# Rotated 3x3 grouped convolution plus focused linear attention with a depthwise term

A Trainium2 kernel in Tile, and a series of changes to it. Each change is traced through the code, then its result is given.

For each image the kernel takes group statistics, builds rotated 3x3 weights in the generator `prepare`, convolves four units of 16 image rows with TensorE, and then runs focused linear attention with a depthwise term over the convolved image. The stages of neighbouring images are interleaved: key steps of image b advance `prepare` for image b + 1, and attention steps of image b carry the convolution of image b + 1 and the statistics of image b + 2. Matmul outputs live in five `ps` banks, two `psk` banks and one `pss` bank; ScalarE and VectorE copy them out, GpSimd takes products and powers, and `nc.sync` carries the DMAs. Tile orders reads and writes by access history and hands each tag's slots on at a tile's first write. The main loop stands in `with tc.manual_schedule():`, so its instructions keep the written order.

## The inputs

The reference program's inputs, by name, type and shape:

~~~text
x: float32 [16, 256, 64, 64]
L0_conv_base_kernel: float32 [8, 32, 32, 3, 3]
L0_conv_ap_w1: float32 [64, 256]
L0_conv_ap_b1: float32 [64]
L0_conv_ap_w2: float32 [8, 64]
L0_conv_ap_b2: float32 [8]
L0_conv_meta_w1: float32 [64, 256]
L0_conv_meta_b1: float32 [64]
L0_conv_meta_w2: float32 [256, 64]
L0_conv_meta_b2: float32 [256]
L1_conv_Wq: float32 [256, 256]
L1_conv_bq: float32 [256]
L1_conv_Wkv: float32 [512, 256]
L1_conv_bkv: float32 [512]
L1_conv_Wproj: float32 [256, 256]
L1_conv_bproj: float32 [256]
L1_conv_dwc_w: float32 [32, 1, 5, 5]
L1_conv_dwc_b: float32 [32]
L1_conv_scale_param: float32 [1, 1, 256]
~~~

## The kernel

This version passes the check below.

~~~python
import math
from contextlib import ExitStack
import concourse.bass as bass
import concourse.tile as tile
from concourse import mybir
from concourse.bass import ts
from concourse._compat import with_exitstack
F32 = mybir.dt.float32
AF = mybir.ActivationFunctionType
ALU = mybir.AluOpType
AX = mybir.AxisListType
PSUM = bass.MemoryType.PSUM
P = 128
C = 256
H = W = 64
N = H * W
HID = 64
NH, HD = 8, 32
CH = 512
NCH = N // CH
NT = N // P
ROWS = CH // W
LATE, LEAD = 3, 3
UNITS, SECOND = {3: 1, 7: 2, 11: 3}, 9
STATS = {3: (0, 1), 5: (2,), 7: (3, 4), 9: (5, 6), 11: (7,)}
CROWS = CH + 2 * W
BR, BC = 8, 4
NR, NJ = H // BR, W // BC
KR, KC = BR + 4, BC + 4
KS = KC + 1
KP = KR * KS - 1
NV = 6
EPS_GN = 1e-5
EPS = 1e-6
KB = HD * 9
KW = 2 * KB + 2 * P
K_ID, K_G8, K_GM, K_CG, K_SG, K_SEL, K_END = 0, 128, 256, 260, 278, 296, 424
@with_exitstack
def conv_attention(ctx: ExitStack, tc: tile.TileContext, x, consts, kw, b1, w2, b2, b2r,
                   wkv, wq, brow, srow, wp, bp, dwb, band, out):
    nc = tc.nc
    B = x.shape[0]
    def pool(name, bufs, **kw):
        return ctx.enter_context(tc.tile_pool(name=name, bufs=bufs, **kw))
    cp = pool("const", 1)
    xp = pool("xin", 12)
    fmp = pool("fm", 1)
    wsp = pool("ws", 1)
    rp = pool("rows", 2)
    op = pool("outs", 2)
    sp = pool("stats", 2)
    rotp = pool("rot", 1)
    wtp = pool("wt", 1)
    dcp = pool("scratch1", 1, space=bass.MemoryType.DRAM)
    ps = pool("ps", 5, space=PSUM)
    psk = pool("psk", 1, space=PSUM)
    pss = pool("pss", 1, space=PSUM)
    def const(name, shape, src=None):
        t = cp.tile(shape, F32, tag=name, name=name)
        if src is not None:
            nc.sync.dma_start(t, src)
        return t
    def bank(name):
        return ps.tile([P, CH], F32, tag="bank", name=name)
    def halves(a):
        return a.rearrange("(t p) n -> p t n", p=P)
    state = {}
    def load_stats(b, i):
        if i == 0:
            state[b] = {"x": {}, "k": {}, "xs": {},
                        "st": sp.tile([P, 2, NCH, 6], F32, tag="st0", name=f"st0_{b}", bufs=1)}
            if b > 1:
                state[b]["xw"] = wsp.tile([P, 2, CH], F32, tag="wkv", name=f"xs_{b}")
        if b > 1:
            xt = state[b]["xw"]
            for t in range(2):
                nc.sync.dma_start(xt[:, t, :], x[b, ts(t, P), ts(i, CH)])
        else:
            xt = xp.tile([P, 2, CH], F32, tag="x", name=f"xs_{b}_{i}")
            nc.sync.dma_start(xt, halves(x[b])[:, :, ts(i, CH)])
        state[b]["xs"][i] = xt
    def take_stats(b, i):
        xt = state[b]["xs"].pop(i)
        for t in range(2):
            nc.vector.bn_stats(state[b]["st"][:, t, i, :], xt[:, t, :])
    for i in range(NCH):
        load_stats(0, i)
        take_stats(0, i)
    ct = const("consts", [P, K_END], consts)
    ident = ct[:, K_ID:K_ID + P]
    g8 = ct[:, K_G8:K_G8 + P]
    gmask = ct[:, K_GM:K_GM + 4]
    cgrid = ct[:, K_CG:K_CG + 18]
    sgrid = ct[:, K_SG:K_SG + 18]
    sel = ct[:, K_SEL:K_SEL + P]
    b1_t = const("b1", [HID, 2], b1)
    w2_t = const("w2", [HID, 2 * C], w2)
    b2_t = const("b2", [P, 2], b2)
    b2r_t = const("b2r", [P, 2, HD], b2r)
    mhalf = const("mhalf", [P, 2])
    nc.gpsimd.memset(mhalf, -0.5)
    phalf = const("phalf", [P, 2])
    nc.gpsimd.memset(phalf, 0.5)
    pi2 = const("pi2", [P, 1])
    nc.gpsimd.memset(pi2, math.pi / 2)
    xbuf = [const("xr", [P, 4, CROWS])]
    xbuf.append(fmp.tile([P, 16, C], F32, tag="fm", name="xr_first").rearrange("p T n -> p (T n)")
                [:, 0:4 * CROWS].rearrange("p (g n) -> p g n", g=4))
    def rows_of(b, u):
        return xbuf[u % 2 if b == 0 else 0]
    vbuf = []
    for n in range(NV):
        v = const(f"v{n}", [P, 2, HD + 1, NH])
        nc.gpsimd.memset(v[:, :, HD, :], 1.0)
        vbuf.append(v)
    def gn_coefs(st, b, which):
        mv = sp.tile([P, 2, 2], F32, tag="mv", name=f"mv{which}_{b}")
        for t in range(2):
            nc.vector.bn_aggr(mv[:, t, :], st[:, t])
        yield
        mean, var = mv[:, :, 0], mv[:, :, 1]
        co = sp.tile([P, 5, 2], F32, tag=f"co{which}", name=f"co{which}_{b}")
        a, pooled, d, v, m = (co[:, k, :] for k in range(5))
        pm = pss.tile([P, 2], F32, tag="small", name=f"pm{which}_{b}")
        nc.tensor.matmul(pm, lhsT=g8, rhs=mean, start=True, stop=True)
        nc.vector.tensor_copy(m, pm)
        nc.vector.tensor_sub(d, mean, m)
        nc.vector.tensor_mul(v, d, d)
        nc.vector.tensor_add(v, v, var)
        yield
        pv = pss.tile([P, 2], F32, tag="small", name=f"pv{which}_{b}")
        nc.tensor.matmul(pv, lhsT=g8, rhs=v, start=True, stop=True)
        vs = sp.tile([P, 2], F32, tag="vs", name=f"vs{which}_{b}")
        nc.vector.tensor_scalar(vs, pv, EPS_GN, None, ALU.add)
        nc.gpsimd.tensor_tensor(a, vs, mhalf, ALU.pow)
        yield
        if which == 0:
            nc.vector.tensor_mul(pooled, d, a)
        return a, pooled, m
    def load_kernels(b):
        state[b]["kw"] = xp.tile([P, KW], F32, tag="x", name=f"kw_{b}")
        nc.sync.dma_start(state[b]["kw"], kw)
    def prepare(b):
        a, pooled, mean = yield from gn_coefs(state[b]["st"], b, 0)
        kw_t = state[b]["kw"]
        w1_t = kw_t[:, 2 * KB:KW].rearrange("p (t n) -> p t n", t=2)
        gm = rotp.tile([P, 2, 4], F32, tag="gm", name=f"gm_{b}")
        for t in range(2):
            nc.vector.tensor_scalar(gm[:, t, :], gmask, mean[:, t:t + 1], None, ALU.mult)
        yield
        ph = pss.tile([HID, 2], F32, tag="small", name=f"ph_{b}")
        for k in range(2):
            for t in range(2):
                nc.tensor.matmul(ph[:, k:k + 1], lhsT=w1_t[:, t, ts(k, HID)], rhs=pooled[:, t:t + 1],
                                 start=t == 0, stop=t == 1)
        h = sp.tile([HID, 2], F32, tag="h", name=f"h_{b}")
        nc.vector.tensor_add(h, ph, b1_t)
        nc.vector.tensor_scalar(h, h, 0.0, None, ALU.max)
        yield
        pa = pss.tile([P, 2 + 2 * HD], F32, tag="small", name=f"pa_{b}")
        for k in range(2):
            nc.tensor.matmul(pa[:, k:k + 1], lhsT=w2_t[:, ts(k, P)], rhs=h[:, 0:1], start=True, stop=True)
        pmod = pa[:, 2:].rearrange("p (t o) -> p t o", t=2)
        for t in range(2):
            for j in range(4):
                nc.tensor.matmul(pmod[ts(j, HD), t, :], lhsT=h[:, 1:2].to_broadcast([HID, HD]),
                                 rhs=w2_t[:, C + HD * (4 * t + j):C + HD * (4 * t + j + 1)], start=True, stop=True,
                                 tile_position=(0, HD * j))
        z = sp.tile([P, 2], F32, tag="z", name=f"z_{b}")
        nc.vector.tensor_add(z, pa[:, 0:2], b2_t)
        mod = rotp.tile([P, 2, HD], F32, tag="mod", name=f"mod_{b}")
        nc.vector.tensor_add(mod, pmod, b2r_t)
        nc.scalar.activation(mod, mod, AF.Tanh, scale=0.5)
        cs = sp.tile([P, 3, 2], F32, tag="cs", name=f"cs_{b}")
        nc.scalar.activation(cs[:, 2, :], z, AF.Tanh)
        nc.scalar.activation(cs[:, 0, :], cs[:, 2, :], AF.Sin, bias=pi2, scale=math.pi / 4)
        nc.scalar.activation(cs[:, 1, :], cs[:, 2, :], AF.Sin, scale=math.pi / 4)
        yield
        edge = wtp.tile([P, NH], F32, tag="edge", name=f"edge_{b}")
        pe = pss.tile([P, NH], F32, tag="small", name=f"pedge_{b}")
        nc.tensor.matmul(pe, lhsT=sel, rhs=gm.rearrange("p t j -> p (t j)"), start=True, stop=True)
        nc.vector.tensor_copy(edge, pe)
        state[b]["edge"] = edge
        nc.vector.tensor_scalar(mod, mod, 0.5, 0.5, ALU.mult, ALU.add)
        yield
        wt = wtp.tile([P, 4, 9, HD], F32, tag="wt", name=f"wt_{b}")
        shift = wtp.tile([P, 2, 4], F32, tag="shift", name=f"shift_{b}")
        state[b]["wt"], state[b]["shift"] = wt, shift
        mixes, bases, rots, sums = [], [], [], []
        def weights(t):
            u = rotp.tile([P, 18], F32, tag="u", name=f"u_{b}_{t}")
            nc.vector.tensor_scalar(u, cgrid, cs[:, 0, t:t + 1], None, ALU.mult)
            nc.vector.scalar_tensor_tensor(u, sgrid, cs[:, 1, t:t + 1], u, ALU.mult, ALU.add)
            hat = rotp.tile([P, 3, 18], F32, tag="hat", name=f"hat_{b}_{t}")
            nc.vector.tensor_scalar(hat[:, 0, :], u, -1.0, 0.0, ALU.mult, ALU.max)
            nc.vector.tensor_scalar(hat[:, 2, :], u, 0.0, None, ALU.max)
            nc.vector.tensor_add(u, hat[:, 0, :], hat[:, 2, :])
            nc.vector.tensor_scalar(hat[:, 1, :], u, -1.0, 1.0, ALU.mult, ALU.add)
            yield
            mix = rotp.tile([P, 9, 9], F32, tag="mix", name=f"mix_{b}_{t}", bufs=2)
            hx = hat[:, :, 0:9].rearrange("p k n -> p n k")
            hy = hat[:, :, 9:18].rearrange("p k n -> p n k")
            nc.vector.tensor_scalar(hat[:, :, 9:18], hat[:, :, 9:18], a[:, t:t + 1], None, ALU.mult)
            nc.vector.tensor_mul(
                mix.rearrange("p n (y x) -> p n y x", y=3),
                hy.unsqueeze(3).to_broadcast([P, 9, 3, 3]),
                hx.unsqueeze(2).to_broadcast([P, 9, 3, 3]),
            )
            base = kw_t[:, ts(t, KB)].rearrange("p (o q) -> p o q", q=9)
            nc.gpsimd.tensor_mul(base, base, mod[:, t].unsqueeze(2).to_broadcast([P, HD, 9]))
            rots.append(rotp.tile([P, 9, HD], F32, tag="rotw", name=f"rot_{b}_{t}", bufs=2))
            mixes.append(mix)
            bases.append(base)
        def products(t, n):
            tmp = xp.tile([P, 3, HD, 9], F32, tag="x", name=f"rtmp_{b}_{t}_{n}")
            nc.gpsimd.tensor_mul(
                tmp,
                mixes[t][:, 3 * n:3 * n + 3, :].unsqueeze(2).to_broadcast([P, 3, HD, 9]),
                bases[t].unsqueeze(1).to_broadcast([P, 3, HD, 9]),
            )
            return tmp
        def reduce(t, n, tmp):
            nc.vector.tensor_reduce(rots[t][:, 3 * n:3 * n + 3], tmp, AX.X, ALU.add)
        def finish(t):
            rs = rotp.tile([P, 3, HD], F32, tag="rsum", name=f"rsum_{b}_{t}")
            nc.vector.tensor_reduce(rs, rots[t].rearrange("p (r x) o -> p x o r", x=3), AX.X, ALU.add)
            sums.append(rs)
            nc.vector.tensor_add(rots[t][:, 4], rots[t][:, 4], sel[:, 0:HD])
        def spread(t, js):
            for j in js:
                for q in (t, 2 + t):
                    nc.scalar.copy(wt[ts(q, HD), j], rots[t][ts(j, HD)])
        def shifts(t):
            pb = pss.tile([P, 3], F32, tag="small", name=f"pbias_{b}_{t}")
            for j in range(4):
                for dx in range(3):
                    nc.tensor.matmul(pb[ts(j, HD), dx:dx + 1], lhsT=sums[t][:, dx, :], rhs=gm[:, t, j:j + 1],
                                     start=True, stop=True, tile_position=(0, HD * j))
            nc.vector.tensor_copy(shift[:, t, 0:3], pb)
            nc.vector.tensor_reduce(shift[:, t, 3:4], shift[:, t, 0:3], AX.X, ALU.add)
            nc.vector.tensor_scalar(shift[:, t, 3:4], shift[:, t, 3:4], -1.0, None, ALU.mult)
        yield from weights(0)
        yield
        for t in range(2):
            for n in range(3):
                tmp = products(t, n)
                if n == 0 and t == 1:
                    spread(0, (2, 3))
                if n == 1 and t == 1:
                    shifts(0)
                yield
                reduce(t, n, tmp)
                if n == 0 and t == 0:
                    yield from weights(1)
                if n == 2:
                    finish(t)
                    yield
                    spread(t, (0, 1))
                    if t == 0:
                        continue
                    yield
                    spread(1, (2, 3))
                    shifts(1)
                else:
                    yield
    def load_rows(b, u):
        for q in range(4):
            i, t = 2 * u + q // 2, q % 2
            src = x[b, ts(t, P)].rearrange("(g c) n -> c g n", g=4)
            lo, hi = CH * i - W, CH * (i + 1) + W
            d = rows_of(b, u)[ts(q, HD)]
            mean = state[b]["edge"][ts(q, HD), ts(t, 4)].unsqueeze(2).to_broadcast([HD, 4, W])
            if lo < 0:
                nc.gpsimd.tensor_copy(d[:, :, 0:W], mean)
                nc.sync.dma_start(d[:, :, W:CROWS], src[:, :, 0:hi])
            elif hi > N:
                nc.gpsimd.tensor_copy(d[:, :, CROWS - W:CROWS], mean)
                nc.sync.dma_start(d[:, :, 0:CROWS - W], src[:, :, lo:N])
            else:
                nc.sync.dma_start(d, src[:, :, lo:hi])
    def convolve(b, u):
        wt = state[b]["wt"]
        g = rows_of(b, u).rearrange("p g (r w) -> p g r w", w=W)
        pcs = state[b]["pc"] = [bank(f"pc_{b}_{u}_{q}") for q in range(4)]
        order = (4, 3, 5, 1, 0, 2, 7, 6, 8)
        with tc.manual_schedule(engines={mybir.EngineType.PE}):
            for k in order:
                r, dx = divmod(k, 3)
                to, of = max(0, 1 - dx), max(0, dx - 1)
                n = W - abs(dx - 1)
                for j in range(4):
                    for q in range(4):
                        nc.tensor.matmul(
                            pcs[q].rearrange("p (r w) -> p r w", w=W)[ts(j, HD), :, to:to + n],
                            lhsT=wt[ts(q, HD), j, k, :],
                            rhs=g[ts(q, HD), j, r:r + ROWS, of:of + n],
                            start=k == order[0], stop=k == order[-1],
                            tile_position=(HD * q, HD * j),
                        )
    def evict(b, u, q):
        i, t = 2 * u + q // 2, q % 2
        if t == 0:
            state[b]["x"][i] = xp.tile([P, 2, CH], F32, tag="x", name=f"x_{b}_{i}")
        nc.scalar.activation(state[b]["x"][i][:, t, :], state[b]["pc"][q], AF.Identity,
                             bias=state[b]["shift"][:, t, 3:4])
    def settle(b, u, q):
        i, t = 2 * u + q // 2, q % 2
        if u == 0 and q == 0:
            state[b]["st1"] = sp.tile([P, 2, NCH, 6], F32, tag="st1", name=f"st1_{b}")
        xt, shift = state[b]["x"][i], state[b]["shift"]
        e = xt[:, t, :].rearrange("p (r w) -> p r w", w=W)[:, :, 0:W:W - 1]
        nc.vector.tensor_add(e, e, shift[:, t, 0:3:2].unsqueeze(1).to_broadcast([P, ROWS, 2]))
        nc.vector.bn_stats(state[b]["st1"][:, t, i, :], xt[:, t, :])
    load_kernels(0)
    for _ in prepare(0):
        pass
    for u in range(2):
        load_rows(0, u)
    wp_t = const("wp", [P, 2, C], halves(wp))
    bp_t = const("bp", [P, 2], bp)
    dwb_t = const("dwb", [P, 2], dwb)
    band_t = const("band", [KP, HD, BR * BC], band)
    eps_t = const("eps", [P, C])
    wscr = dcp.tile([P, 2, 3 * C], F32, tag="wraw", name="wraw")
    bscr = dcp.tile([1, 3 * C], F32, tag="braw", name="braw")
    wl = {}
    for name, src, bsrc in (("kv", wkv, brow[C:3 * C]), ("q", wq, brow[0:C])):
        n = src.shape[1]
        w = xp.tile([P, 2, n], F32, tag="x", name=f"wl{name}")
        nc.sync.dma_start(w, halves(src))
        br = rp.tile([1, n], F32, tag="r0", name=f"bl{name}", bufs=5)
        nc.sync.dma_start(br, bsrc.unsqueeze(0))
        wl[name] = (w, br)
    inv_t, sa, se, su = (
        wsp.tile([P, C], F32, tag=k, name=f"soft{n}") for n, k in enumerate(("wkv", "wq", "bkv", "bq"))
    )
    sw = rp.tile([P, C], F32, tag="r1", name="soft4")
    nc.sync.dma_start(inv_t, srow.partition_broadcast(P))
    nc.scalar.activation(sa, inv_t, AF.Abs)
    nc.scalar.activation(se, sa, AF.Exp, scale=-1.0)
    nc.vector.tensor_scalar(su, se, 1.0, None, ALU.add)
    nc.scalar.activation(sa, su, AF.Ln)
    nc.vector.tensor_scalar(su, su, -1.0, None, ALU.add)
    nc.vector.tensor_scalar(sw, su, 1e-30, None, ALU.max)
    nc.vector.reciprocal(sw, sw)
    nc.vector.tensor_mul(sa, sa, sw)
    nc.vector.tensor_scalar(su, su, 0.0, None, ALU.is_equal)
    nc.vector.tensor_add(sa, sa, su)
    nc.vector.tensor_mul(sa, sa, se)
    nc.vector.tensor_scalar(inv_t, inv_t, 0.0, None, ALU.max)
    nc.vector.tensor_add(inv_t, inv_t, sa)
    nc.vector.reciprocal(inv_t, inv_t)
    nc.vector.tensor_scalar(eps_t, inv_t, EPS, None, ALU.mult)
    for (w, br), lo in zip(wl.values(), (0, 2 * C)):
        for t in range(2):
            nc.vector.tensor_mul(w[:, t, 0:C], w[:, t, 0:C], inv_t)
        nc.vector.tensor_mul(br[:, 0:C], br[:, 0:C], inv_t[0:1])
        n = w.shape[2]
        nc.sync.dma_start(wscr[:, :, lo:lo + n], w)
        nc.sync.dma_start(bscr[:, lo:lo + n], br)
    pb = pss.tile([P, 2], F32, tag="small", name="pb")
    for co in range(2):
        for t in range(2):
            nc.tensor.matmul(pb[:, co:co + 1], lhsT=wp_t[:, t, ts(co, P)], rhs=dwb_t[:, t:t + 1],
                             start=t == 0, stop=t == 1)
    nc.vector.tensor_add(bp_t, bp_t, pb)
    vpad = [dcp.tile([BC, H + 4, NJ, C], F32, tag=f"vpad{n}", name=f"vpad{n}") for n in range(2)]
    zt = xp.tile([BC * NJ, 2, C], F32, tag="x", name="zero")
    nc.gpsimd.memset(zt, 0.0)
    for v in vpad:
        for k in range(BC):
            for y in (0, H + 2):
                nc.sync.dma_start(v[k, y:y + 2].rearrange("y j n -> j y n"), zt[0:NJ])
    vh = const("vh", [KP, NR // 2, NJ, C])
    nc.gpsimd.memset(vh, 0.0)
    def fold_load(b, name):
        lo, n = (0, 2 * C) if name == "kv" else (2 * C, C)
        w = wsp.tile([P, 2, n], F32, tag=f"w{name}", name=f"w{name}_{b}")
        nc.sync.dma_start(w, wscr[:, :, lo:lo + n])
        br = wsp.tile([P, n], F32, tag=f"b{name}", name=f"b{name}_{b}")
        nc.sync.dma_start(br, bscr[0, lo:lo + n].partition_broadcast(P))
        state[b][name] = (w, br)
    def fold_scale(b, name):
        w, _ = state[b][name]
        for t in range(2):
            nc.vector.tensor_scalar(w[:, t, :], w[:, t, :], state[b]["gn1"][0][:, t:t + 1], None, ALU.mult)
    def fold_shift(b, name):
        w, br = state[b][name]
        n = br.shape[1]
        pb = bank(f"pb{name}_{b}")
        for t in range(2):
            nc.tensor.matmul(pb[:, 0:n], lhsT=state[b]["gn1"][1][:, t:t + 1].to_broadcast([P, P]), rhs=w[:, t, :],
                             start=t == 0, stop=t == 1)
        nc.vector.tensor_sub(br, br, pb[:, 0:n])
    def norm1(b):
        a, _, m = yield from gn_coefs(state[b]["st1"], b, 1)
        state[b]["gn1"] = (a, m)
        fold_scale(b, "kv")
        yield
        fold_shift(b, "kv")
    def focus(r, name):
        return {"r": r, "name": name, "s": sp.tile([P, 4, 2], F32, tag="s", name=f"s_{name}", bufs=5)}
    def relu(f):
        nc.vector.scalar_tensor_tensor(f["r"], f["r"], 0.0, eps_t.unsqueeze(1).to_broadcast([P, 2, C]),
                                       ALU.max, ALU.add)
    def squares(f, k):
        if k == 0:
            f["r2"] = rp.tile([P, 2, C], F32, tag="r1", name=f"r2_{f['name']}")
        for j in range(2):
            nc.scalar.activation(f["r2"][:, j, :], f["r"][:, j, :], AF.Square, accum_out=f["s"][:, k, j:j + 1])
    def cube(f):
        nc.gpsimd.tensor_mul(f["r"], f["r2"], f["r"])
    def ratio(f, inverse):
        s2, s6, q = (f["s"][:, k, :] for k in range(3))
        over, under = (s6, s2) if inverse else (s2, s6)
        nc.vector.reciprocal(q, under)
        nc.vector.tensor_mul(q, q, over)
    def root(f):
        nc.gpsimd.tensor_tensor(f["s"][:, 3, :], f["s"][:, 2, :], phalf, ALU.pow)
    def key_products(b, n, j):
        w, _ = state[b]["kv"]
        if j == 0:
            r = rp.tile([P, 2, C], F32, tag="r0", name=f"rk_{b}_{n}", bufs=5)
            state[b]["k"][n] = focus(r, f"k_{b}_{n}")
            state[b]["k"][n]["pm"] = []
        T = 2 * n + j
        pm = bank(f"pk_{b}_{T}")
        for t in range(2):
            nc.tensor.matmul(pm, lhsT=state[b]["x"][n // 2][:, t, T % BC:CH:BC], rhs=w[:, t, :],
                             start=t == 0, stop=t == 1)
        state[b]["k"][n]["pm"].append(pm)
    def key_bias(b, n, j):
        _, br = state[b]["kv"]
        f = state[b]["k"][n]
        pm = f["pm"][j]
        nc.vector.tensor_add(f["r"][:, j, :], pm[:, 0:C], br[:, 0:C])
        if j == 1:
            relu(f)
        nc.vector.tensor_add(vbuf[n % NV][:, j, 0:HD, :].rearrange("p c h -> p (c h)"), pm[:, C:2 * C], br[:, C:2 * C])
    def key_store(b, n):
        for j in range(2):
            k, y = (2 * n + j) % BC, ROWS * (n // 2) + 2
            nc.sync.dma_start(vpad[b % 2][k, y:y + ROWS].rearrange("y j n -> (y j) n"),
                              vbuf[n % NV][:, j, 0:HD, :].rearrange("p c h -> p (c h)"))
    def key_scale(b, n):
        f = state[b]["k"][n]
        for j in range(2):
            nc.scalar.mul(f["r"][:, j, :], f["r"][:, j, :], f["s"][:, 3, j:j + 1])
    def values(b, n):
        if n == 0:
            state[b]["pkv"] = [psk.tile([P, HD + 1, 4], F32, tag=f"kv{hh}", name=f"pkv{hh}_{b}") for hh in range(2)]
        pkv = state[b]["pkv"]
        r = state[b]["k"].pop(n)["r"]
        for j in range(2):
            T = 2 * n + j
            for hh in range(2):
                nc.tensor.matmul(
                    pkv[hh],
                    lhsT=r[:, j, ts(hh, P)],
                    rhs=vbuf[n % NV][:, j, :, 4 * hh:4 * hh + 4],
                    start=T == 0, stop=T == NT - 1,
                )
        if n == NT // 2 - 1:
            kvx = sp.tile([P, 2, HD + 1, 4], F32, tag="kvx", name=f"kvx_{b}", bufs=1)
            for hh in range(2):
                nc.vector.tensor_mul(kvx[:, hh], pkv[hh], gmask.unsqueeze(1).to_broadcast([P, HD + 1, 4]))
            state[b]["kvx"] = kvx
    def load_blocks(b, n):
        quarter, c = divmod(n, KC)
        k, J = (c - 2) % BC, (c - 2) // BC
        lo, hi = max(0, -J), min(NJ, NJ - J)
        R = NR // 4 * quarter
        v = vpad[b % 2]
        at = ((k * (H + 4) + BR * R) * NJ + lo + J) * C
        nc.sync.dma_start(
            vh[c:KP:KS, ts(quarter % 2, NR // 4), lo:hi, :].rearrange("p R J n -> p R (J n)"),
            bass.AP(v.tensor, v.offset + at, [[NJ * C, KR], [BR * NJ * C, NR // 4], [1, (hi - lo) * C]]),
        )
    def depthwise(b, half, c):
        if c == 0:
            state[b]["fm"] = fmp.tile([P, 16, C], F32, tag="fm", name=f"fm_{b}_{half}")
        fm = state[b]["fm"]
        vb = vh.rearrange("p R (m j) (c h) -> p R m j c h", j=4, h=NH)
        pd = bank(f"pd_{b}_{half}_{c}").rearrange("p (k n) -> p k n", k=4)
        for k in range(4):
            for j in range(4):
                nc.tensor.matmul(
                    pd[ts(j, HD), k, :].rearrange("p (R m h) -> p R m h", R=4, m=4),
                    lhsT=band_t[:, c + k, :],
                    rhs=vb[:, :, :, j, c + k, :],
                    start=True, stop=True,
                    tile_position=(0, HD * j),
                )
        nc.scalar.copy(fm[:, :, c * NH:(c + 4) * NH].rearrange("p T (k h) -> p k T h", k=4),
                       pd.rearrange("p k (T h) -> p k T h", h=NH))
    def blocked(b, m):
        i, R = divmod(m, 2)
        xq = op.tile([P, 2, 2 * P], F32, tag="xq", name=f"xq_{b}_{m}")
        xt = state[b]["x"][i].rearrange("p t (y R J c) -> p t R J y c", y=BR, R=2, c=BC)
        for t in range(2):
            nc.scalar.copy(xq[:, t, :].rearrange("p (J y c) -> p J y c", y=BR, c=BC), xt[:, t, R])
        state[b]["xq"][m] = xq
    def query_products(b, m):
        xq, (w, _) = state[b]["xq"].pop(m), state[b]["q"]
        pq = bank(f"pq_{b}_{m}").rearrange("p (j n) -> p j n", j=2)
        for j in range(2):
            for t in range(2):
                nc.tensor.matmul(pq[:, j, :], lhsT=xq[:, t, ts(j, P)], rhs=w[:, t, :],
                                 start=t == 0, stop=t == 1)
        f = focus(rp.tile([P, 2, C], F32, tag="r0", name=f"rq_{b}_{m}", bufs=5), f"q_{b}_{m}")
        f["pq"] = pq
        state[b]["f"][m] = f
    def query_bias(b, m):
        f = state[b]["f"][m]
        nc.vector.tensor_add(f["r"], f["pq"], state[b]["q"][1].unsqueeze(1).to_broadcast([P, 2, C]))
        relu(f)
    def turn(b, m):
        pt = bank(f"pt_{b}_{m}").rearrange("p (t j n) -> p t j n", t=2, j=2)
        for j in range(2):
            for t in range(2):
                nc.tensor.transpose(pt[:, t, j, :], state[b]["f"][m]["r"][:, j, ts(t, P)], ident)
        state[b]["pt"] = pt
    def turned(b, m):
        qT = op.tile([P, 2, 2, P], F32, tag="qT", name=f"qT_{b}_{m}", bufs=1)
        nc.scalar.copy(qT, state[b]["pt"])
        state[b]["qT"] = qT
    def attend(b, m):
        kvx, fm, qT = state[b]["kvx"], state[b]["fm"], state[b]["qT"]
        factor = state[b]["f"].pop(m)["s"][:, 3, :]
        z = op.tile([P, 2, NH], F32, tag="zz", name=f"zz_{b}_{m}")
        pns = []
        for j in range(2):
            pn = psk.tile([P, HD + 1, NH], F32, tag=f"kv{j}", name=f"pn_{b}_{m}_{j}")
            for hh in range(2):
                nc.tensor.matmul(pn[:, :, 4 * hh:4 * hh + 4], lhsT=qT[:, hh, j, :], rhs=kvx[:, hh],
                                 start=True, stop=True)
            nc.vector.scalar_tensor_tensor(z[:, j, :], factor[:, j:j + 1].to_broadcast([P, NH]), EPS, pn[:, HD, :],
                                           ALU.mult, ALU.add)
            pns.append(pn)
        nc.vector.reciprocal(z, z)
        state[b]["o"] = []
        for j in range(2):
            o = op.tile([P, HD, NH], F32, tag="o", name=f"o_{b}_{m}_{j}")
            nc.vector.tensor_mul(o, pns[j][:, 0:HD, :], z[:, j, :].unsqueeze(1).to_broadcast([P, HD, NH]))
            o = o.rearrange("p c h -> p (c h)")
            nc.gpsimd.tensor_add(o, o, fm[:, 2 * (m % NCH) + j, :])
            state[b]["o"].append(o)
    def turn_back(b, m):
        po = bank(f"po_{b}_{m}").rearrange("p (t j n) -> p t j n", t=2, j=2)
        for j in range(2):
            for t in range(2):
                nc.tensor.transpose(po[:, t, j, :], state[b]["o"][j][:, ts(t, P)], ident)
        oT = op.tile([P, 2, 2 * P], F32, tag="oT", name=f"oT_{b}_{m}", bufs=1)
        nc.scalar.copy(oT.rearrange("p t (j n) -> p t j n", j=2), po)
        state[b]["oT"] = oT
    def project(b, m):
        oT = state[b]["oT"]
        py = bank(f"py_{b}_{m}").rearrange("p (t y n) -> p t y n", t=2, y=BR)
        for co in range(2):
            for t in range(2):
                nc.tensor.matmul(
                    py[:, co].rearrange("p y (J c) -> p J y c", c=BC),
                    lhsT=wp_t[:, t, ts(co, P)],
                    rhs=oT[:, t, :].rearrange("p (J y c) -> p J y c", y=BR, c=BC),
                    start=t == 0, stop=t == 1,
                )
        state[b]["py"] = py
    def add_up(b, m):
        i, R = divmod(m, 2)
        xt = state[b]["x"][i].rearrange("p t (y R n) -> p t R y n", y=BR, R=2)
        for co in range(2):
            nc.vector.scalar_tensor_tensor(xt[:, co, R], state[b]["py"][:, co], bp_t[:, co:co + 1], xt[:, co, R],
                                           ALU.add, ALU.add)
    def store(b, m):
        i, R = divmod(m, 2)
        if R == 1:
            nc.sync.dma_start(halves(out[b])[:, :, ts(i, CH)], state[b]["x"].pop(i))
    def more_stats(b, i):
        take_stats(b, i)
        if i + 1 < NCH:
            load_stats(b, i + 1)
    for u in range(NCH // 2):
        convolve(0, u)
        for q in range(4):
            evict(0, u, q)
            settle(0, u, q)
        if u < 2:
            load_rows(0, u + 2)
    fold_load(0, "kv")
    for _ in norm1(0):
        pass
    NP = NT // 2
    def key_step(b, n, made):
        k = state[b]["k"]
        key_products(b, n, 0)
        if n >= 2:
            ratio(k[n - 2], False)
            root(k[n - 2])
        if n >= 1:
            squares(k[n - 1], 0)
            cube(k[n - 1])
        if n >= 2:
            key_scale(b, n - 2)
        key_bias(b, n, 0)
        next(made, None)
        key_products(b, n, 1)
        if n >= 1:
            squares(k[n - 1], 1)
        key_bias(b, n, 1)
        if n >= LATE:
            values(b, n - LATE)
        next(made, None)
    def between(b, more):
        k, f = state[b]["k"], state[b]["f"]
        query_products(b, 0)
        if more:
            convolve(b + 1, 0)
        ratio(k[NP - 2], False)
        root(k[NP - 2])
        squares(k[NP - 1], 0)
        cube(k[NP - 1])
        key_scale(b, NP - 2)
        query_bias(b, 0)
        blocked(b, 2)
        squares(k[NP - 1], 1)
        ratio(k[NP - 1], False)
        root(k[NP - 1])
        key_scale(b, NP - 1)
        squares(f[0], 0)
        cube(f[0])
        query_products(b, 1)
        query_bias(b, 1)
        for n in range(NP - LATE, NP):
            values(b, n)
        if more:
            for q in range(4):
                evict(b + 1, 0, q)
        squares(f[0], 1)
        squares(f[1], 0)
        if more and b + 2 < B:
            load_stats(b + 2, 0)
        if more:
            load_rows(b + 1, 1)
        for c in range(0, HD, 4):
            depthwise(b, 0, c)
        if more:
            for q in range(4):
                settle(b + 1, 0, q)
    def attention_step(b, p, chain):
        more = b + 1 < B
        f = state[b]["f"]
        n = p - NP + 1 if more else -1
        u = UNITS.get(p - 1) if more else None
        if p - 1 < NP:
            ratio(f[p - 1], True)
            root(f[p - 1])
        if u:
            evict(b + 1, u, 0)
        if p >= 3:
            add_up(b, p - 3)
        if p - 1 < NP:
            turn(b, p - 1)
            turned(b, p - 1)
        if u:
            evict(b + 1, u, 1)
            settle(b + 1, u, 0)
            settle(b + 1, u, 1)
        if p < NP:
            cube(f[p])
        if p + 1 < NP:
            query_products(b, p + 1)
            query_bias(b, p + 1)
        if chain and p < NP - 1:
            next(chain, None)
        if n >= 0:
            k = state[b + 1]["k"]
            key_products(b + 1, n, 0)
            key_products(b + 1, n, 1)
            if n == 2:
                ratio(k[0], False)
                root(k[0])
            if n >= 1:
                squares(k[n - 1], 0)
                cube(k[n - 1])
            key_bias(b + 1, n, 0)
            key_bias(b + 1, n, 1)
        if u:
            evict(b + 1, u, 2)
        if p == SECOND:
            for c in range(0, HD, 4):
                depthwise(b, 1, c)
            if b + 2 < B:
                for i in STATS[p]:
                    more_stats(b + 2, i)
        if p >= 2:
            turn_back(b, p - 2)
        if u:
            evict(b + 1, u, 3)
        if p + 2 < NP:
            blocked(b, p + 2)
        if p < NP:
            squares(f[p], 1)
        if p + 1 < NP:
            squares(f[p + 1], 0)
        if n == 2:
            key_scale(b + 1, 0)
        if n >= 1:
            squares(k[n - 1], 1)
        if p - 1 < NP:
            attend(b, p - 1)
        if p >= 2:
            project(b, p - 2)
        if u:
            settle(b + 1, u, 2)
            settle(b + 1, u, 3)
        if chain:
            next(chain, None)
        if p <= NCH:
            load_blocks(b, 2 * p + 14)
            load_blocks(b, 2 * p + 15)
        if u and u < 3:
            load_rows(b + 1, u + 1)
        if p >= 3:
            store(b, p - 3)
        if n >= 1:
            key_store(b + 1, n - 1)
        if more and p in UNITS:
            u = UNITS[p]
            convolve(b + 1, u)
        if b + 2 < B and p in STATS and p != SECOND:
            for i in STATS[p]:
                more_stats(b + 2, i)
    with tc.manual_schedule():
        fold_load(0, "q")
        made = iter(())
        for b in range(B):
            more = b + 1 < B
            state[b]["f"], state[b]["xq"] = {}, {}
            for n in range(0 if b == 0 else LEAD, NP):
                if b == 0 and n < 4:
                    load_stats(1, 2 * n)
                    load_stats(1, 2 * n + 1)
                if b == 0 and n == 4:
                    load_kernels(1)
                    made = prepare(1)
                key_step(b, n, made)
                if b == 0 and n < 4:
                    take_stats(1, 2 * n)
                    take_stats(1, 2 * n + 1)
                if n >= 1:
                    key_store(b, n - 1)
                if b > 0 and n == LEAD:
                    fold_load(b, "q")
                if n == 5:
                    fold_scale(b, "q")
                if n == 6:
                    fold_shift(b, "q")
                if 7 <= n < 15:
                    load_blocks(b, 2 * n - 14)
                    load_blocks(b, 2 * n - 13)
                if more and n == 11:
                    load_rows(b + 1, 0)
                if n >= NP - 2:
                    blocked(b, n - NP + 2)
            key_store(b, NP - 1)
            for _ in made:
                pass
            between(b, more)
            chain = None
            for p in range(1, NP + 2):
                if more and p == 12:
                    fold_load(b + 1, "kv")
                if more and p == 13:
                    chain = norm1(b + 1)
                    next(chain)
                if b + 2 < B and p == NP - 1:
                    made = prepare(b + 2)
                    load_kernels(b + 2)
                attention_step(b, p, chain if p >= 13 else None)
                if p >= NP - 1:
                    next(made, None)
            add_up(b, NP - 1)
            store(b, NP - 1)
            del state[b]
def kernel(**inputs):
    import numpy as np
    import concourse.bacc as bacc
    from concourse.bass_utils import run_bass_kernel_spmd
    a = {k.replace("L0_conv_", "").replace("L1_conv_", ""): np.asarray(v) for k, v in inputs.items()}
    x = a["x"]
    B = x.shape[0]
    p = np.arange(P)
    grid = np.arange(3, dtype=np.float32) - 1
    yy, xx = (v.ravel() for v in np.meshgrid(grid, grid, indexing="ij"))
    consts = np.concatenate(
        [
            np.eye(P),
            (p[:, None] // 8 == p[None, :] // 8) / 8.0,
            p[:, None] // HD == np.arange(4)[None, :],
            np.tile(np.concatenate([xx, yy]), (P, 1)),
            np.tile(np.concatenate([yy, -xx]), (P, 1)),
            np.tile(np.eye(HD), (4, 4)),
        ],
        axis=1,
    ).astype(np.float32)
    def by_channel(v):
        return v.reshape(NH, HD, *v.shape[1:]).swapaxes(0, 1).reshape(v.shape)
    def by_half(v):
        return v.reshape(2, P, -1).swapaxes(0, 1).reshape(P, -1)
    def column(v):
        return v.reshape(2, P).T
    wkv, bkv = a["Wkv"], a["bkv"]
    band = np.zeros((KR, KS, HD, BR, BC), np.float32)
    for r in range(BR):
        for c in range(BC):
            band[r:r + 5, c:c + 5, :, r, c] = a["dwc_w"][:, 0].transpose(1, 2, 0)
    arrays = {
        "x": x.reshape(B, C, N),
        "consts": consts,
        "kw": np.concatenate([by_half(a["base_kernel"].transpose(0, 2, 1, 3, 4).reshape(C, KB)),
                              by_half(np.concatenate([a["ap_w1"], a["meta_w1"]]).T)], axis=1),
        "b1": np.stack([a["ap_b1"], a["meta_b1"]], axis=1),
        "w2": np.concatenate([np.repeat(a["ap_w2"].T, HD, axis=1), a["meta_w2"].T], axis=1),
        "b2": column(np.repeat(a["ap_b2"], HD)),
        "b2r": np.repeat(a["meta_b2"].reshape(2, 4, 1, HD), HD, axis=2).reshape(2, P, HD).swapaxes(0, 1),
        "wkv": np.concatenate([wkv[:C], by_channel(wkv[C:])]).T,
        "wq": a["Wq"].T,
        "brow": np.concatenate([a["bq"], bkv[:C], by_channel(bkv[C:])]),
        "srow": a["scale_param"].reshape(C),
        "wp": by_channel(a["Wproj"].T),
        "bp": column(a["bproj"]),
        "dwb": column(np.repeat(a["dwc_b"], NH)),
        "band": band.reshape(KR * KS, HD, BR * BC)[:KP],
    }
    arrays = {f"in_{k}": np.ascontiguousarray(v) for k, v in arrays.items()}
    nc = bacc.Bacc("TRN2", target_bir_lowering=False, num_devices=1)
    args = [
        nc.dram_tensor(k, v.shape, mybir.dt.from_np(v.dtype), kind="ExternalInput").ap()
        for k, v in arrays.items()
    ]
    out = nc.dram_tensor("out", (B, C, N), F32, kind="ExternalOutput").ap()
    with tile.TileContext(nc) as tc:
        conv_attention(tc, *args, out)
    r = run_bass_kernel_spmd(nc, [arrays], core_ids=[0])
    return r.results[0]["out"].reshape(x.shape)
~~~

## The check

Each version is built for the chip and then run in the instruction-level simulator with its race detector on. The run must end, and the outputs must be finite and agree with the reference within bounds. A version can fail by a data race (a PSUM bank conflict among them), a semaphore race, a deadlock, NaN or inf, wrong values, a read of memory that it has not written, or a refusal by the build. The simulator fills memory that was never written with NaN and refuses most reads of bytes that still belong to an earlier tile. Tile gives a tile its slot at its first write; tiles of one tag take their slots in the order in which the code first writes them, while other ready work may be reordered; a deadlock over slots is found when the kernel is built.

## Change 1, to the kernel above

~~~diff
--- before.py
+++ after.py
@@ -246,7 +246,6 @@
                 tmp = products(t, n)
                 if n == 0 and t == 1:
                     spread(0, (2, 3))
-                if n == 1 and t == 1:
                     shifts(0)
                 yield
                 reduce(t, n, tmp)
@@ -718,8 +717,6 @@
         if p <= NCH:
             load_blocks(b, 2 * p + 14)
             load_blocks(b, 2 * p + 15)
-        if u and u < 3:
-            load_rows(b + 1, u + 1)
         if p >= 3:
             store(b, p - 3)
         if n >= 1:
@@ -727,6 +724,8 @@
         if more and p in UNITS:
             u = UNITS[p]
             convolve(b + 1, u)
+            if u < 3:
+                load_rows(b + 1, u + 1)
         if b + 2 < B and p in STATS and p != SECOND:
             for i in STATS[p]:
                 more_stats(b + 2, i)
~~~

The change calls `shifts(0)` right after `spread(0, (2, 3))` and moves `load_rows(b + 1, u + 1)` to directly after `convolve(b + 1, u)`. Two things are to be checked: whether every matmul of `convolve(b + 1, u)` has read `xr` before `load_rows` overwrites it, and whether `sums[0]` is complete and the `small` slot of `pss` can be freed when `shifts(0)` runs.

`convolve(b + 1, u)` issues 9 x 4 x 4 = 144 matmuls that read `xbuf[0]`, because `rows_of` returns that tile for every image above 0. `load_rows(b + 1, u + 1)` now follows them and writes the same tile, so Tile makes its DMAs, and the `nc.gpsimd.tensor_copy` edge copies of unit 3, wait for those reads. Unit 2 is loaded at p = 3 and read at p = 7; unit 3 is loaded at p = 7 and read at p = 11.

The matmuls need four of the five `ps` banks. The fifth holds the step's `py`; its `pt`, `pq` and `po` were copied out by earlier lines. Nothing queued behind the DMAs or the edge copies feeds the matmuls, so the wait ends.

`finish(0)` writes all of `sums[0]` with one `tensor_reduce` in the pass t = 0, n = 2, before `products(1, 0)`. The `small` tile before `pb` is `pe`, whose only reader, `nc.vector.tensor_copy(edge, pe)`, stands before `weights(0)`. The slot is free for `pb`, which is copied into `shift` in the same call.

Verdict: it passes the check.

Result: the version passed the check.

## Change 2, on top of change 1

~~~diff
--- before.py
+++ after.py
@@ -636,10 +636,10 @@
                 evict(b + 1, 0, q)
         squares(f[0], 1)
         squares(f[1], 0)
-        if more and b + 2 < B:
-            load_stats(b + 2, 0)
         if more:
             load_rows(b + 1, 1)
+            if b + 2 < B:
+                load_stats(b + 2, 0)
         for c in range(0, HD, 4):
             depthwise(b, 0, c)
         if more:
~~~

The change issues `load_stats(b + 2, 0)` after `load_rows(b + 1, 1)` in `between` instead of before it. Two things are to be checked: whether the `xr` DMAs of `load_rows` can finish without waiting on anything queued behind them on `nc.sync`, and whether the `wkv` slot passes from the key weights to `xs` only after the last `key_products` read.

`load_rows(b + 1, 1)` writes `xbuf[0]`, last read by the 144 matmuls of `convolve(b + 1, 0)` earlier in `between`, so its four DMAs wait for those. The matmuls read `xr` rows sent at n = 11 and `wt`, finished by `for _ in made`. They fill four `ps` banks while the fifth holds `pq` of `query_products(b, 0)`; the `pk` tiles that had the banks before were read by `key_bias`. None of this comes from `load_stats(b + 2, 0)`, now behind them on `nc.sync`, so the `xr` DMAs go out and the queue moves on.

The tag `wkv` has one slot, held by the key weights of image b. Their last readers are the matmuls of `key_products(b, 15, 1)`, in the last `key_step` before `between`. Tile passes the slot to `xs` at the first DMA of `load_stats`, behind those reads. `take_stats(b + 2, 0)` reads it at p = 3. `fold_load(b + 1, "kv")` takes the slot at p = 12, after `take_stats(b + 2, 7)` at p = 11.

Verdict: it passes the check.

Result: the version passed the check.

## Change 3, on top of change 2

~~~diff
--- before.py
+++ after.py
@@ -197,7 +197,7 @@
             nc.vector.tensor_add(u, hat[:, 0, :], hat[:, 2, :])
             nc.vector.tensor_scalar(hat[:, 1, :], u, -1.0, 1.0, ALU.mult, ALU.add)
             yield
-            mix = rotp.tile([P, 9, 9], F32, tag="mix", name=f"mix_{b}_{t}", bufs=2)
+            mix = rotp.tile([P, 9, 9], F32, tag="mix", name=f"mix_{b}_{t}")
             hx = hat[:, :, 0:9].rearrange("p k n -> p n k")
             hy = hat[:, :, 9:18].rearrange("p k n -> p n k")
             nc.vector.tensor_scalar(hat[:, :, 9:18], hat[:, :, 9:18], a[:, t:t + 1], None, ALU.mult)
@@ -246,6 +246,7 @@
                 tmp = products(t, n)
                 if n == 0 and t == 1:
                     spread(0, (2, 3))
+                if n == 1 and t == 1:
                     shifts(0)
                 yield
                 reduce(t, n, tmp)
~~~

The change gives `mix` the default single buffer of `rotp` and puts `shifts(0)` back under `n == 1 and t == 1`. Two things are to be checked: whether every read of `mix_{b}_0` by `products` can complete without waiting on work behind the first write of `mix_{b}_1`, and whether `shifts(0)` reads `sums[0]` before `finish(1)` takes the `rsum` slot.

`rotp` is `pool("rot", 1)`, so `mix` now has one slot. Inside `with tc.manual_schedule():`, `key_step` advances `prepare(1)` twice per n from n = 4. The twelfth advance, at n = 9, writes `mix_1_1` with `nc.vector.tensor_mul`. The reads of `mix_1_0` by `products(0, 1)` and `products(0, 2)` follow at n = 10 and n = 11. The block keeps the written order, and the Trainium skill (PSUM — Partial Sum Buffer) calls the VectorE and GpSimd queues strict FIFO.

The write of `mix_1_1` waits for the slot that `mix_1_0` holds. That slot waits for `products(0, 1)` on GpSimd, which stands behind `root(k[n - 2])` of n = 10. This `root` reads the quotient of `ratio(k[8], False)`, which is VectorE work behind the write of `mix_1_1`. The circle is closed with one slot and one holder. `prepare(0)` stands outside the block, where ready products may go first.

`shifts(0)` at t = 1, n = 1 reads `sums[0]` a pass before `finish(1)` writes `rsum`. That place is in order, but the build stops at `mix_1_1`.

Verdict: it deadlocks.

Result: the version deadlocked.

~~~text
DeadlockException: Deadlock detected!
Tile mix_1_1_1493 (needed by I-1495, InstTensorTensor from kernel.py::204) is waiting for a slot of tag 'mix' of pool 'rot' (bufs=1); all of that tag's slots are held by mix_1_0_1433.
If the tiles on a line above must be live at the same time, raise bufs= for their tag or give some of them another tag.
  line 842, in kernel: with tile.TileContext(nc) as tc:
~~~

## Change 4, to the kernel above

~~~diff
--- before.py
+++ after.py
@@ -246,7 +246,6 @@
                 tmp = products(t, n)
                 if n == 0 and t == 1:
                     spread(0, (2, 3))
-                if n == 1 and t == 1:
                     shifts(0)
                 yield
                 reduce(t, n, tmp)
~~~

The change moves `shifts(0)` in `prepare` from the `n == 1` pass of `t == 1` to the `n == 0` pass, after `spread(0, (2, 3))`. Two things are to be checked: whether `finish(0)` has written all of `sums[0]` before the matmuls of `shifts(0)` read it, and whether the `small` slot of `pss` can be freed for `pb` at that point.

`finish(0)` runs in the pass t = 0, n = 2. Its first instruction, one `nc.vector.tensor_reduce` over all nine planes of `rots[0]`, writes the whole [P, 3, HD] tile, after `reduce(0, 0)` to `reduce(0, 2)`. The pass t = 1, n = 0 starts one `yield` later, so the twelve matmuls with `lhsT=sums[t][:, dx, :]` come after that write and Tile makes them wait for it. `rsum` has one slot, and `finish(1)` stands two passes further on.

`pss` has one `small` slot. In `prepare` its tiles are `pm`, `pv`, `ph`, `pa`, `pe` and then `pb`, and each is read in the segment that writes it. The reader of `pe`, `nc.vector.tensor_copy(edge, pe)`, stands before `weights(0)`.

`norm1(b + 1)` uses the same tag, but it ends at p = 14, before `made = prepare(b + 2)` at p = 15. Key steps use `ps` and `psk`. `pb` is copied into `shift` in the same call, and the former `shift` was last read by `settle` at p = 12 (that of image 0 in the prologue), so both slots pass on.

Verdict: it passes the check.

Result: the version passed the check.

## Change 5, on top of change 4

~~~diff
--- before.py
+++ after.py
@@ -717,8 +717,6 @@
         if p <= NCH:
             load_blocks(b, 2 * p + 14)
             load_blocks(b, 2 * p + 15)
-        if u and u < 3:
-            load_rows(b + 1, u + 1)
         if p >= 3:
             store(b, p - 3)
         if n >= 1:
~~~

The change deletes the guarded call `load_rows(b + 1, u + 1)` from `attention_step`. Two things are to be checked: whether `xr` holds the rows of unit `u` whenever `convolve(b + 1, u)` reads it, and whether `shifts(0)`, in its place after `spread(0, (2, 3))`, finds `sums[0]` complete.

For every image above 0, `rows_of` returns `xbuf[0]`, so `xr` holds one unit at a time. After the deletion such an image is loaded by `load_rows(b + 1, 0)` at n = 11 and `load_rows(b + 1, 1)` in `between`, for units 0 and 1. `UNITS = {3: 1, 7: 2, 11: 3}` still calls `convolve(b + 1, 2)` at p = 7 and `convolve(b + 1, 3)` at p = 11. Both read what unit 1 left: image rows 15 to 24 and 23 to 32, where unit 2 needs 31 to 40 and 39 to 48.

Those bytes were written, so no NaN arises and no wait is left open. `evict` puts the results into chunks i = 4 to 7, image rows 32 to 63, and they go on into `bn_stats`, the keys and the stored output. Image 0 keeps its prologue loads.

`finish(0)` writes `sums[0]` with one `tensor_reduce` in the pass t = 0, n = 2, before `shifts(0)` in the pass t = 1, n = 0, so `shift` is right. The lower half of every later image is convolved from the wrong rows.

Verdict: it gives wrong values.

Result: the version gave wrong values.

~~~text
output 0 (16, 256, 64, 64): relative error 9.576e-01 (under 2e-2 is asked for); farthest at (5, 240, 35, 39): -9.719820976257324 for 6.409329891204834
~~~
